# Gated masked cross-attention plus gated feed-forward with ternary weights

A Trainium2 kernel in raw Bass, and a series of changes to it. Each change is traced through the code, then its result is given.

The kernel handles batches in groups of `GB` = 4, and each `stretch` runs the feed-forward of one group `F` beside the attention of the next group `A`, in `SLOTS` slots that PE, ACT, the vector engine and Pool each walk in their own program order. PE does all transposes and matmuls into eight PSUM banks (`Tb`, `Sb`, `Rb`, `Ub`). ACT copies high parts out and applies Exp and Tanh, the vector engine does normalisation, softmax pieces, residuals and low parts, Pool does bias, `rstd` and `context_low`, and SP issues the DMAs. The prologue and the first full stretch also turn w1, w3 and w2 into transposed ternary tiles through `weights`, `total`, `mean_of`, `clip` and `put_tiles`. Only semaphore counts such as `nb(G, k)` and `nh(G, c)` order the engines, and a `Tb` or `Ub` bank is reused after the count named by `t_released` or `u_released`, or by `wait_put` for the w1 and w3 tiles.

## The inputs

The reference program's inputs, by name, type and shape:

~~~text
x: float32 [32, 100, 512]
ctx_2048: float32 [32, 361, 512]
mask_BxS2_bk0: bool [32, 361]
g_xattn: float32 [1]
g_ffn: float32 [1]
L0_ffn_w1: float32 [1365, 512]
L0_ffn_w3: float32 [1365, 512]
L0_ffn_w2: float32 [512, 1365]
~~~

## The kernel

This version passes the check below.

~~~python
import concourse.bass as bass
from concourse import mybir
from contextlib import ExitStack
class Group:
    def __init__(self, g, parity, half, first=False):
        self.g, self.parity, self.half, self.first = g, parity, half, first
def static_group(g):
    return Group(g, g % 2, g // 2, g == 0)
def gated_block(nc, x, ctx_in, mask, g_xattn, g_ffn, w1, w3, w2, out):
    fp32, fp32r, fp16 = mybir.dt.float32, mybir.dt.float32r, mybir.dt.float16
    u8 = mybir.dt.uint8
    ALU = mybir.AluOpType
    ACT = mybir.ActivationFunctionType
    AX = mybir.AxisListType
    B, S, D = x.shape
    M = ctx_in.shape[1]
    H = w1.shape[0]
    P = 128
    DC = D // P
    MC = -(-M // P)
    MR = M - (MC - 1) * P
    HC = -(-H // P)
    HR = H - (HC - 1) * P
    HP = HC * P
    GB = 4
    NG = B // GB
    NT = GB * S
    EPS = 1e-5
    XS = 1024.0
    GS = 0.125
    NEG = -1e30
    SCALE = float(D) ** -0.5
    N_W = float(H * D)
    MAGIC = 1.5 * 2 ** 23
    MP = M + M % 2
    N_CONSTS = 9
    HSLOTS = 2 * HC
    YSLOTS = 2 * DC
    SLOTS = HSLOTS + YSLOTS
    BASE = [2, 8, 15, 21]
    STEPS = [("x1T", 0), ("cT0", 0), ("cT1", 1), ("cT2", 1), ("cT3", 2), ("scores", 3), ("PT", 5),
             ("readout", 6), ("x2T", 8)]
    CN, SMAX, SEXP, X1, LN2 = 1, 3, 4, 6, 7
    T_STEPS = ("x1T", "cT0", "cT1", "cT2", "cT3", "PT", "x2T")
    NTB = 2
    NUB = 4
    def steps_at(s):
        return [(k, name) for k in range(GB) for name, off in STEPS if BASE[k] + off == s]
    T_ORDER = [(k, name) for s in range(SLOTS) for k, name in steps_at(s) if name in T_STEPS]
    assert len(T_ORDER) == GB * len(T_STEPS) and len(T_ORDER) % NTB == 0
    U_ORDER = [(kind, c) for c in range(HC) for kind in ("u1", "u3")]
    U_ORDER += [("yT", c) for c in range(DC)] + [("out", k) for k in range(GB)]
    assert 2 * len(U_ORDER) % NUB == 0
    HQ = 4
    W2_TILES = [(d, q) for d in range(DC) for q in range(-(-HC // HQ))]
    W2_SUM, W2_TOTAL = [1, 2, 3, 4], 6
    W2_QUANT = [7, 9, 13, 18]
    W2_PUT = [(11, 0, 4), (15, 4, 8), (20, 8, 12)]
    assert W2_PUT[-1][2] == len(W2_TILES) and W2_PUT[-1][0] < HSLOTS and all((b - a) % NUB == 0 for _, a, b in W2_PUT)
    W13_SUM, W13_ROUND, W13_PUT = [6, 14], [7, 16], [12, 20]
    U_ORDER0 = []
    for n, tile in enumerate(U_ORDER):
        U_ORDER0.append(tile)
        U_ORDER0 += [("w2", t) for s, a, b in W2_PUT if s == n for t in range(a, b)]
    N_W13 = 2 * HC
    ctx = ExitStack()
    with ctx:
        def sb(name, shape, dt=fp32):
            return ctx.enter_context(nc.sbuf_tensor(name, shape, dt))
        def sem(name):
            return ctx.enter_context(nc.semaphore(name))
        x_in = [sb(f"x_in{k}", [S, D]) for k in range(GB)]
        c_in = [sb(f"c_in{i}", [P, MC, D]) for i in range(2)]
        mask_in = [sb(f"mask_in{p}", [S, GB * M], u8) for p in range(2)]
        bias = [sb(f"bias{i}", [S, M]) for i in range(2)]
        xh1 = [sb(f"xh1_{i}", [S, D]) for i in range(2)]
        xT1 = [sb(f"xT1_{part}", [P, DC, S], fp32r) for part in ("hi", "lo")]
        cT = [sb(f"cT_{part}", [P, DC, MP], fp32r) for part in ("hi", "lo")]
        cn = [sb(f"cn_{part}", [P, MC, D], fp32r) for part in ("hi", "lo")]
        probT = [sb(f"probT_{part}", [P, MC, S], fp32r) for part in ("hi", "lo")]
        score = [sb(f"score_{i}", [S, M]) for i in range(2)]
        prob = [sb(f"prob_{i}", [S, MC * P]) for i in range(2)]
        xh2 = [sb(f"xh2_{i}", [S, D]) for i in range(2)]
        x1 = [[sb(f"x1_{p}{k}", [S, D]) for k in range(GB)] for p in range(2)]
        x2hi = [sb(f"x2hi{p}", [P, DC, NT], fp16) for p in range(2)]
        x2lo = [sb(f"x2lo{p}", [P, DC, NT], fp16) for p in range(2)]
        st1 = [sb(f"st1_{i}", [S, 6]) for i in range(2)]
        mv1 = [sb(f"mv1_{i}", [S, 2]) for i in range(2)]
        rs1 = [sb(f"rs1_{i}", [S, 2]) for i in range(2)]
        st2 = [sb(f"st2_{i}", [S, 6]) for i in range(2)]
        mv2 = [sb(f"mv2_{i}", [S, 2]) for i in range(2)]
        rs2 = [sb(f"rs2_{i}", [S, 2]) for i in range(2)]
        smax = [sb(f"smax_{i}", [S, 1]) for i in range(2)]
        nmax = [sb(f"nmax_{i}", [S, 1]) for i in range(2)]
        gate = [sb(f"gate_{i}", [S, 1]) for i in range(2)]
        rsum = [sb(f"rsum_{i}", [S, 1]) for i in range(2)]
        rinv = [sb(f"rinv_{i}", [S, 1]) for i in range(2)]
        alpha = [sb(f"alpha_{i}", [S, 1]) for i in range(2)]
        region = [sb("region0", [P, HC * D]), sb("region1", [P, max(6 * NT + DC * NT + GB * D, HC * D)])]
        wraw = [region[i][:, 0:HC * D] for i in range(2)]
        parts = region[0][:, 0:HC * NT].bitcast(fp16).rearrange("p (a c t) -> p a c t", a=2, t=NT)
        ghi, glo = parts[:, 0, :, :], parts[:, 1, :, :]
        work = region[1]
        th, au, gf = [[work[:, (2 * n + i) * NT:(2 * n + i + 1) * NT] for i in range(2)] for n in range(3)]
        yT = work[:, 6 * NT:(6 + DC) * NT].rearrange("p (c t) -> p c t", t=NT)
        fin = [work[0:S, (6 + DC) * NT + k * D:(6 + DC) * NT + (k + 1) * D] for k in range(GB)]
        w2raw = [sb(f"w2raw{i}", [P, HP]) for i in range(2)]
        w1T = sb("w1T", [P, DC, HP], fp16)
        w3T = sb("w3T", [P, DC, HP], fp16)
        w2T = sb("w2T", [P, HC, D], fp16)
        asum = sb("asum", [P, 2 * HC + DC])
        magic = sb("magic", [P, 2])
        inv = sb("inv", [P, 3])
        tot = sb("tot", [P, 3])
        half = sb("half", [P, 3])
        ident = sb("ident", [P, P])
        ones = sb("ones", [P, P])
        power = sb("power", [P, 1])
        gates = sb("gates", [P, 2])
        tgates = sb("tgates", [P, 2])
        c_tanh = sb("c_tanh", [P, 1])
        beta = sb("beta", [P, 1])
        btmp = sb("btmp", [P, 2])
        def bank(name):
            return ctx.enter_context(nc.psum_tensor(name, [P, 512], fp32))
        Tb = [bank(f"Tb{i}") for i in range(NTB)]
        Sb = bank("Sb")
        Rb = bank("Rb")
        Ub = [bank(f"Ub{i}") for i in range(NUB)]
        x_loaded = [sem(f"x_loaded{k}") for k in range(GB)]
        c_loaded = [sem(f"c_loaded{i}") for i in range(2)]
        mask_loaded = [sem(f"mask_loaded{p}") for p in range(2)]
        w_loaded = [sem(f"w_loaded{n}") for n in range(2)]
        w2_loaded = [sem(f"w2_loaded{i}") for i in range(2)]
        gates_loaded = sem("gates_loaded")
        stored = [sem(f"stored{k}") for k in range(GB)]
        cpad_ready = sem("cpad_ready")
        consts_ready = sem("consts_ready")
        wpad_ready = sem("wpad_ready")
        setup_done = sem("setup_done")
        setup_chain = sem("setup_chain")
        tanh_ready = sem("tanh_ready")
        asum_ready = sem("asum_ready")
        tot_ready = sem("tot_ready")
        tot_read = sem("tot_read")
        inv_ready = sem("inv_ready")
        rounded = sem("rounded")
        wq_ready = sem("wq_ready")
        wt_ready = sem("wt_ready")
        wt_act = sem("wt_act")
        wt_dve = sem("wt_dve")
        coef_ready = sem("coef_ready")
        bias_ready = sem("bias_ready")
        stats1 = sem("stats1")
        rstd1 = sem("rstd1")
        xh1_ready = sem("xh1_ready")
        t_ready = sem("t_ready")
        xT1_ready = sem("xT1_ready")
        xT1lo_ready = sem("xT1lo_ready")
        cT_ready = sem("cT_ready")
        cTlo_ready = sem("cTlo_ready")
        cn_ready = sem("cn_ready")
        cnlo_ready = sem("cnlo_ready")
        scores_ready = sem("scores_ready")
        masked_ready = sem("masked_ready")
        nmax_ready = sem("nmax_ready")
        gate_ready = sem("gate_ready")
        prob_ready = sem("prob_ready")
        rinv_ready = sem("rinv_ready")
        alpha_ready = sem("alpha_ready")
        probT_ready = sem("probT_ready")
        probTlo_ready = sem("probTlo_ready")
        readout_ready = sem("readout_ready")
        x1_ready = sem("x1_ready")
        stats2 = sem("stats2")
        rstd2 = sem("rstd2")
        xh2_ready = sem("xh2_ready")
        x2hi_ready = sem("x2hi_ready")
        x2lo_ready = sem("x2lo_ready")
        ln_chain = sem("ln_chain")
        u1_ready = sem("u1_ready")
        u3_ready = sem("u3_ready")
        th_ready = sem("th_ready")
        au_ready = sem("au_ready")
        gf_ready = sem("gf_ready")
        ghi_ready = sem("ghi_ready")
        glo_ready = sem("glo_ready")
        yps_ready = sem("yps_ready")
        yT_ready = sem("yT_ready")
        out_ready = sem("out_ready")
        fin_ready = sem("fin_ready")
        block = ctx.enter_context(nc.Block())
        def nb(G, k):
            return G.g * GB + (k + 1)
        def nh(G, c):
            return G.g * HC + (c + 1)
        def nt(G, pos):
            return G.g * len(T_ORDER) + (pos + 1)
        def t_released(G, k, name):
            if name == "x1T":
                return xT1lo_ready, nb(G, k)
            if name.startswith("cT"):
                return cTlo_ready, (G.g * GB + k) * DC + int(name[2]) + 1
            if name == "PT":
                return probTlo_ready, nb(G, k)
            return x2lo_ready, nb(G, k)
        def wait_alone(eng, *waits):
            values = [v if isinstance(v, int) else eng.to_reg(v) for _, v in waits]
            eng.wait_ge(setup_done, 1)
            for (semaphore, _), value in zip(waits, values):
                eng.wait_ge(semaphore, value)
        def before(G):
            return Group(G.g - 1, 1 - G.parity, None)
        def wait_t_bank(eng, G, pos):
            if pos >= NTB:
                eng.wait_ge(*t_released(G, *T_ORDER[pos - NTB]))
            elif not G.first:
                eng.wait_ge(*t_released(before(G), *T_ORDER[pos - NTB]))
        def u_order(G):
            return U_ORDER0 if G.first else U_ORDER
        def u_released(G, kind, c):
            if kind == "w2":
                t = N_W13 + c
                return (wt_act if t % 2 == 0 else wt_dve), t // 2 + 1
            if kind == "u1":
                return au_ready, nh(G, c)
            if kind == "u3":
                return gf_ready, nh(G, c)
            if kind == "yT":
                return yT_ready, G.g * DC + (c + 1)
            return fin_ready, nb(G, c)
        def wait_u_bank(eng, G, pos):
            if pos >= NUB:
                eng.wait_ge(*u_released(G, *u_order(G)[pos - NUB]))
            elif not G.first:
                eng.wait_ge(*u_released(before(G), *U_ORDER[pos - NUB]))
        def wait_put(eng, n_tiles):
            eng.wait_ge(wt_act, (n_tiles + 1) // 2)
            if n_tiles >= 2:
                eng.wait_ge(wt_dve, n_tiles // 2)
        def t_bank(k, name):
            return Tb[T_ORDER.index((k, name)) % NTB]
        def u_bank(G, kind, c):
            return Ub[(u_order(G).index((kind, c)) + len(U_ORDER) * G.parity) % NUB]
        def put_tiles(eng, first, end, engine_parity):
            for t in range(first, end):
                if t % 2 != engine_parity:
                    continue
                eng.wait_ge(wt_ready, t + 1)
                if t < N_W13:
                    n, c = t // HC, t % HC
                    src = Ub[t % NUB][:, 0:DC * P].rearrange("p (c h) -> p c h", h=P)
                    dst = (w1T, w3T)[n][:, :, c * P:(c + 1) * P]
                else:
                    d, q = W2_TILES[t - N_W13]
                    h = min(HC - q * HQ, HQ)
                    src = u_bank(static_group(0), "w2", t - N_W13)[:, 0:h * P].rearrange("p (c h) -> p c h", h=P)
                    dst = w2T[:, q * HQ:q * HQ + h, d * P:(d + 1) * P]
                if engine_parity == 0:
                    eng.activation(dst, src, ACT.Identity, bias=magic[:, 1:2]).then_inc(wt_act, 1)
                else:
                    eng.tensor_scalar(dst, src, MAGIC, None, ALU.subtract).then_inc(wt_dve, 1)
        def w_rows(w):
            return w[0:(HC - 1) * P, :].rearrange("(c p) d -> p c d", p=P)
        @block.sync
        def _(sp):
            def load_x(G, k):
                b = G.g * GB + k
                if not G.first:
                    sp.wait_ge(x1_ready, nb(G, k) - GB)
                sp.dma_start(x_in[k][:, :], x[bass.ds(b, 1), :, :].rearrange("a s d -> (a s) d")).then_inc(x_loaded[k], 16)
            def load_context(G, k):
                i, b = k % 2, G.g * GB + k
                if k >= 2 or not G.first:
                    was, kw = (G, k - 2) if k >= 2 else (before(G), k + 2)
                    wait_alone(sp, (cnlo_ready, nb(G, k) - 2), (t_ready, nt(was, T_ORDER.index((kw, "cT3")))))
                src = ctx_in[bass.ds(b, 1), :, :].rearrange("a m d -> (a m) d")
                sp.dma_start(c_in[i][:, 0:MC - 1, :],
                             src[0:(MC - 1) * P, :].rearrange("(c p) d -> p c d", p=P)).then_inc(c_loaded[i], 16)
                sp.dma_start(c_in[i][0:MR, MC - 1, :], src[(MC - 1) * P:M, :]).then_inc(c_loaded[i], 16)
            def load_mask(G):
                b = G.g * GB
                rows = mask[bass.ds(b, GB), :].rearrange("(a b) m -> a (b m)", a=1)
                sp.dma_start(mask_in[G.parity][:, :], rows.broadcast_to([S, GB * M])).then_inc(mask_loaded[G.parity], 16)
            def store_batch(G, k):
                b = G.g * GB + k
                sp.wait_ge(fin_ready, nb(G, k))
                sp.dma_start(out[bass.ds(b, 1), :, :].rearrange("a s d -> (a s) d"), fin[k]).then_inc(stored[k], 16)
            first = static_group(0)
            def load_w13(n):
                sp.wait_ge(wpad_ready, n + 1)
                dst = wraw[n].rearrange("p (c d) -> p c d", d=D)
                w = (w1, w3)[n]
                sp.dma_start(dst[:, 0:HC - 1, :], w_rows(w)).then_inc(w_loaded[n], 16)
                sp.dma_start(dst[0:HR, HC - 1, :], w[(HC - 1) * P:H, :]).then_inc(w_loaded[n], 16)
            load_x(first, 0)
            load_mask(first)
            sp.dma_start(gates[:, 0:1], g_xattn.rearrange("(a b) -> a b", a=1).broadcast_to([P, 1])).then_inc(gates_loaded, 16)
            sp.dma_start(gates[:, 1:2], g_ffn.rearrange("(a b) -> a b", a=1).broadcast_to([P, 1])).then_inc(gates_loaded, 16)
            sp.wait_ge(cpad_ready, 2)
            load_context(first, 0)
            load_w13(0)
            load_x(first, 1)
            load_context(first, 1)
            load_w13(1)
            load_x(first, 2)
            load_x(first, 3)
            def load_w2(n):
                if n < 2:
                    sp.wait_ge(wpad_ready, 3 + n)
                elif n < 2 + DC:
                    sp.wait_ge(asum_ready, 2 + n - 1)
                else:
                    sp.wait_ge(wt_ready, N_W13 + (n - DC - 1) * (len(W2_TILES) // DC))
                d = n % DC
                sp.dma_start(w2raw[n % 2][:, 0:H], w2[d * P:(d + 1) * P, :]).then_inc(w2_loaded[n % 2], 16)
            def stretch(F, A, last=False):
                if A is not None:
                    nxt = Group(A.g + 1, 1 - A.parity, None)
                    if not last:
                        if not A.first:
                            sp.wait_ge(bias_ready, A.g * GB)
                        load_mask(nxt)
                    for k in range(GB):
                        if F is not None and F.first and k == 2:
                            load_w2(DC + 3)
                        if k < 2:
                            load_context(A, k + 2)
                        elif not last:
                            load_context(nxt, k - 2)
                        if F is not None and F.first and k == 1:
                            load_w2(DC + 2)
                        if not last:
                            load_x(nxt, k)
                if F is not None:
                    for k in range(GB):
                        store_batch(F, k)
            stretch(None, static_group(0))
            for n in range(DC + 2):
                load_w2(n)
            stretch(static_group(0), static_group(1))
            with nc.Fori(0, (NG - 2) // 2 - 1, engines=[sp.engine], hint_back_edge=True) as j:
                stretch(Group(j * 2 + 1, 1, j), Group(j * 2 + 2, 0, j + 1))
                stretch(Group(j * 2 + 2, 0, j + 1), Group(j * 2 + 3, 1, j + 1))
            stretch(static_group(NG - 3), static_group(NG - 2))
            stretch(static_group(NG - 2), static_group(NG - 1), last=True)
            stretch(static_group(NG - 1), None)
            for k in range(GB):
                sp.wait_ge(stored[k], 16 * NG)
        @block.gpsimd
        def _(pool):
            for i in range(2):
                pool.memset(c_in[i][:, MC - 1, :], 0.0).then_inc(cpad_ready, 1)
            for n in range(2):
                pool.memset(wraw[n][:, (HC - 1) * D:HC * D], 0.0).then_inc(wpad_ready, 1)
            for i in range(2):
                pool.memset(w2raw[i][:, H:HP], 0.0).then_inc(wpad_ready, 1)
            pool.memset(ident[:, :], 0.0).then_inc(setup_done, 1)
            pool.wait_ge(setup_done, 1)
            pool.affine_select(out=ident[:, :], in_=ident[:, :], compare_op=ALU.not_equal, fill=1.0, base=0,
                               pattern=[[-1, P]], channel_multiplier=1).then_inc(consts_ready, 1)
            pool.memset(power[:, :], -0.5).then_inc(consts_ready, 1)
            pool.memset(ones[:, :], 1.0).then_inc(consts_ready, 1)
            pool.memset(magic[:, 0:1], MAGIC).then_inc(consts_ready, 1)
            pool.memset(magic[:, 1:2], -MAGIC).then_inc(consts_ready, 1)
            for i in range(2):
                pool.memset(prob[i][:, M:MC * P], 0.0).then_inc(consts_ready, 1)
                pool.memset(cT[i][:, :, M:MP].bitcast(fp32), 0.0).then_inc(consts_ready, 1)
            pool.wait_ge(consts_ready, N_CONSTS)
            def bias_of(G, k):
                used = [(masked_ready, nb(G, k) - 2)] if k >= 2 or not G.first else []
                wait_alone(pool, (mask_loaded[G.parity], (G.half + 1) * 16), *used)
                pool.tensor_scalar(bias[k % 2][:, :], mask_in[G.parity][:, k * M:(k + 1) * M], -NEG, NEG,
                                   ALU.mult, ALU.add).then_inc(bias_ready, 1)
            def context_low(G, k):
                pool.wait_ge(cn_ready, nb(G, k))
                pool.tensor_tensor(cn[1][:, :, :], c_in[k % 2][:, :, :], cn[0][:, :, :].bitcast(fp32), ALU.subtract)\
                    .then_inc(cnlo_ready, 1)
            def rstd(G, k, which):
                i = k % 2
                mv, rs = (mv1, rs1) if which == 1 else (mv2, rs2)
                pool.wait_ge(stats1 if which == 1 else stats2, nb(G, k))
                pool.tensor_tensor(rs[i][:, 0:1], mv[i][:, 1:2], power[0:S, :], ALU.pow)\
                    .then_inc(rstd1 if which == 1 else rstd2, 1)
            def stretch(F, A):
                for s in range(SLOTS):
                    for k in range(GB):
                        if s == BASE[k] - 2:
                            rstd(A, k, 1)
                            bias_of(A, k)
                        if s == BASE[k] + CN:
                            context_low(A, k)
                        if s == BASE[k] + X1:
                            rstd(A, k, 2)
            stretch(None, static_group(0))
            stretch(static_group(0), static_group(1))
            with nc.Fori(0, (NG - 2) // 2, engines=[pool.engine], hint_back_edge=True) as j:
                stretch(None, Group(j * 2 + 2, 0, j + 1))
                stretch(None, Group(j * 2 + 3, 1, j + 1))
        @block.scalar
        def _(act):
            act.wait_ge(gates_loaded, 32)
            act.activation(tgates[:, :], gates[:, :], ACT.Tanh).then_inc(tanh_ready, 1)
            def read_t(G, k, name):
                src = t_bank(k, name)
                if name == "x1T" and (k or not G.first):
                    act.wait_ge(scores_ready, nb(G, k) - 1)
                act.wait_ge(t_ready, nt(G, T_ORDER.index((k, name))))
                if name == "x1T":
                    act.activation(xT1[0][:, :, :], src[:, 0:DC * S].rearrange("p (c s) -> p c s", s=S), ACT.Copy)\
                        .then_inc(xT1_ready, 1)
                elif name.startswith("cT"):
                    act.activation(cT[0][:, int(name[2]), 0:M], src[:, 0:M], ACT.Copy).then_inc(cT_ready, 1)
                elif name == "PT":
                    act.activation(probT[0][:, :, :], src[:, 0:MC * S].rearrange("p (c s) -> p c s", s=S), ACT.Copy)\
                        .then_inc(probT_ready, 1)
                else:
                    act.activation(x2hi[G.parity][:, :, k * S:(k + 1) * S],
                                   src[:, 0:DC * S].rearrange("p (c s) -> p c s", s=S), ACT.Copy, scale=XS)\
                        .then_inc(x2hi_ready, 1)
            def context_high(G, k):
                act.wait_ge(c_loaded[k % 2], (G.g * (GB // 2) + k // 2 + 1) * 32)
                if k or not G.first:
                    act.wait_ge(readout_ready, nb(G, k) - 1)
                act.activation(cn[0][:, :, :], c_in[k % 2][:, :, :], ACT.Copy).then_inc(cn_ready, 1)
            def softmax_exp(G, k):
                i = k % 2
                act.wait_ge(nmax_ready, nb(G, k))
                act.activation(prob[i][:, 0:M], score[i][:, :], ACT.Exp, bias=nmax[i][:, :], scale=SCALE,
                               accum_out=rsum[i][:, :]).then_inc(prob_ready, 1)
            def gate_tanh(G, c):
                act.wait_ge(u1_ready, nh(G, c))
                act.activation(th[c % 2], u_bank(G, "u1", c)[:, 0:NT], ACT.Tanh, scale=c_tanh[:, :])\
                    .then_inc(th_ready, 1)
            def high_part(G, c):
                act.wait_ge(gf_ready, nh(G, c))
                act.activation(ghi[:, c, :], gf[c % 2], ACT.Copy).then_inc(ghi_ready, 1)
            def read_y(G, c):
                act.wait_ge(yps_ready, G.g * DC + (c + 1))
                act.activation(yT[:, c, :], u_bank(G, "yT", c)[:, 0:NT], ACT.Copy).then_inc(yT_ready, 1)
            def round_weights(n, raw, loaded, value):
                act.wait_ge(inv_ready, min(n, 2) + 1)
                if value is not None:
                    act.wait_ge(loaded, value)
                act.activation(raw, raw, ACT.Identity, scale=inv[:, min(n, 2):min(n, 2) + 1], bias=magic[:, 0:1])\
                    .then_inc(rounded, 1)
            def weights(F, A, s):
                if F is None and A.first:
                    for n in range(2):
                        if s == W13_ROUND[n]:
                            round_weights(n, wraw[n], None, None)
                        if s == W13_PUT[n]:
                            put_tiles(act, n * HC, (n + 1) * HC, 0)
                if F is not None and F.first:
                    for d in range(DC):
                        if s == W2_QUANT[d]:
                            round_weights(2 + d, w2raw[d % 2][:, :], w2_loaded[d % 2], (d // 2 + 3) * 16)
                    for at, a, b in W2_PUT:
                        if s == at + 1:
                            put_tiles(act, N_W13 + a, N_W13 + b, 0)
            def stretch(F, A):
                for s in range(SLOTS):
                    if F is not None and s < HSLOTS and s % 2 == 1:
                        gate_tanh(F, s // 2)
                    if A is not None:
                        for k, name in steps_at(s):
                            if name in T_STEPS:
                                read_t(A, k, name)
                        for k in range(GB):
                            if s == BASE[k] + CN:
                                context_high(A, k)
                            if s == BASE[k] + SEXP:
                                softmax_exp(A, k)
                    weights(F, A, s)
                    if F is not None:
                        if 2 <= s <= HSLOTS and s % 2 == 0:
                            high_part(F, s // 2 - 1)
                        if s > HSLOTS and (s - HSLOTS) % 2 == 0:
                            read_y(F, (s - HSLOTS) // 2 - 1)
                if F is not None:
                    read_y(F, DC - 1)
            act.wait_ge(consts_ready, N_CONSTS)
            stretch(None, static_group(0))
            act.wait_ge(coef_ready, 1)
            stretch(static_group(0), static_group(1))
            with nc.Fori(0, (NG - 2) // 2, engines=[act.engine], hint_back_edge=True) as j:
                a = Group(j * 2 + 1, 1, j)
                b = Group(j * 2 + 2, 0, j + 1)
                c = Group(j * 2 + 3, 1, j + 1)
                stretch(a, b)
                stretch(b, c)
            stretch(static_group(NG - 1), None)
        @block.vector
        def _(dve):
            chained = [0]
            def link(ins):
                chained[0] += 1
                ins.then_inc(setup_chain, 1)
                dve.wait_ge(setup_chain, chained[0])
            LN_ORDER = sorted([(BASE[k] - 2, k, 1) for k in range(GB)] + [(BASE[k] + X1, k, 2) for k in range(GB)])
            def stats(G, k, which):
                i = k % 2
                at = G.g * (4 * GB) + 2 * [(q, w) for _, q, w in LN_ORDER].index((k, which))
                src, st, mv = (x_in[k], st1[i], mv1[i]) if which == 1 else (x1[G.parity][k], st2[i], mv2[i])
                if which == 1:
                    dve.wait_ge(x_loaded[k], (G.g + 1) * 16)
                else:
                    dve.wait_ge(x1_ready, nb(G, k))
                dve.bn_stats(st[:, :], src[:, :]).then_inc(ln_chain, 1)
                wait_alone(dve, (ln_chain, at + 1))
                dve.bn_aggr(mv[:, :], st[:, :]).then_inc(ln_chain, 1)
                dve.wait_ge(ln_chain, at + 2)
                dve.tensor_scalar(mv[:, 1:2], mv[:, 1:2], EPS, None, ALU.add)\
                    .then_inc(stats1 if which == 1 else stats2, 1)
            def normalise(G, k, which):
                i = k % 2
                if which == 1:
                    src, mv, rs, dst, ready, done = x_in[k], mv1[i], rs1[i], xh1[i], rstd1, xh1_ready
                else:
                    src, mv, rs, dst, ready, done = x1[G.parity][k], mv2[i], rs2[i], xh2[i], rstd2, xh2_ready
                dve.wait_ge(ready, nb(G, k))
                dve.tensor_scalar(dst[:, :], src[:, :], mv[:, 0:1], rs[:, 0:1], ALU.subtract, ALU.mult)\
                    .then_inc(done, 1)
            def masked_max(G, k):
                i = k % 2
                wait_alone(dve, (scores_ready, nb(G, k)), (bias_ready, nb(G, k)))
                dve.tensor_tensor_reduce(out=score[i][:, :], in0=Sb[0:S, 0:M], in1=bias[i][:, :], scale=1.0, scalar=-3e38,
                                         op0=ALU.add, op1=ALU.max, accum_out=smax[i][:, :]).then_inc(masked_ready, 1)
                dve.wait_ge(masked_ready, nb(G, k))
                dve.tensor_scalar(nmax[i][:, :], smax[i][:, :], -SCALE, None, ALU.mult).then_inc(nmax_ready, 1)
                dve.tensor_scalar(gate[i][:, :], smax[i][:, :], 0.5 * NEG, tgates[0:S, 0:1], ALU.is_gt, ALU.mult)\
                    .then_inc(gate_ready, 1)
            def first_residual(G, k):
                i = k % 2
                dve.wait_ge(prob_ready, nb(G, k))
                dve.reciprocal(rinv[i][:, :], rsum[i][:, :]).then_inc(rinv_ready, 1)
                dve.wait_ge(rinv_ready, nb(G, k))
                dve.wait_ge(gate_ready, nb(G, k))
                dve.tensor_tensor(alpha[i][:, :], rinv[i][:, :], gate[i][:, :], ALU.mult).then_inc(alpha_ready, 1)
                dve.wait_ge(alpha_ready, nb(G, k))
                dve.wait_ge(readout_ready, nb(G, k))
                dve.scalar_tensor_tensor(x1[G.parity][k][:, :], Rb[0:S, :], alpha[i][:, :], x_in[k][:, :],
                                         ALU.mult, ALU.add).then_inc(x1_ready, 1)
            def x2_low(G, k):
                dve.wait_ge(x2hi_ready, nb(G, k))
                dve.scalar_tensor_tensor(x2lo[G.parity][:, :, k * S:(k + 1) * S],
                                         t_bank(k, "x2T")[:, 0:DC * S].rearrange("p (c s) -> p c s", s=S), XS,
                                         x2hi[G.parity][:, :, k * S:(k + 1) * S], ALU.mult, ALU.subtract)\
                    .then_inc(x2lo_ready, 1)
            def low(G, k, name):
                src = t_bank(k, name)
                if name == "x1T":
                    dve.wait_ge(xT1_ready, nb(G, k))
                    dve.tensor_tensor(xT1[1][:, :, :], src[:, 0:DC * S].rearrange("p (c s) -> p c s", s=S),
                                      xT1[0][:, :, :].bitcast(fp32), ALU.subtract).then_inc(xT1lo_ready, 1)
                elif name.startswith("cT"):
                    d = int(name[2])
                    dve.wait_ge(cT_ready, (G.g * GB + k) * DC + d + 1)
                    dve.tensor_tensor(cT[1][:, d, 0:M], src[:, 0:M], cT[0][:, d, 0:M].bitcast(fp32), ALU.subtract)\
                        .then_inc(cTlo_ready, 1)
                elif name == "PT":
                    dve.wait_ge(probT_ready, nb(G, k))
                    dve.tensor_tensor(probT[1][:, :, :], src[:, 0:MC * S].rearrange("p (c s) -> p c s", s=S),
                                      probT[0][:, :, :].bitcast(fp32), ALU.subtract).then_inc(probTlo_ready, 1)
            def silu_part(G, c):
                dve.wait_ge(th_ready, nh(G, c))
                dve.scalar_tensor_tensor(au[c % 2], th[c % 2], 1.0, u_bank(G, "u1", c)[:, 0:NT],
                                         ALU.add, ALU.mult).then_inc(au_ready, 1)
            def gated(G, c):
                dve.wait_ge(au_ready, nh(G, c))
                dve.wait_ge(u3_ready, nh(G, c))
                dve.scalar_tensor_tensor(gf[c % 2], au[c % 2], GS / (2 * XS * XS),
                                         u_bank(G, "u3", c)[:, 0:NT], ALU.mult, ALU.mult).then_inc(gf_ready, 1)
            def low_part(G, c):
                dve.wait_ge(ghi_ready, nh(G, c))
                dve.tensor_tensor(glo[:, c, :], gf[c % 2], ghi[:, c, :], ALU.subtract).then_inc(glo_ready, 1)
            def second_residual(G, k):
                dve.wait_ge(out_ready, nb(G, k))
                if not G.first:
                    dve.wait_ge(stored[k], G.g * 16)
                dve.scalar_tensor_tensor(fin[k], u_bank(G, "out", k)[0:S, :], beta[0:S, :],
                                         x1[G.parity][k][:, :], ALU.mult, ALU.add).then_inc(fin_ready, 1)
            def mean_of(n):
                dve.wait_ge(tot_ready, n + 1)
                cols = HC if n < 2 else DC
                dve.tensor_reduce(tot[:, n:n + 1], Sb[:, MP:MP + cols], AX.X, ALU.add).then_inc(tot_read, 1)
                dve.wait_ge(tot_read, n + 1)
                link(dve.reciprocal(half[:, n:n + 1], tot[:, n:n + 1]))
                dve.tensor_scalar(inv[:, n:n + 1], half[:, n:n + 1], N_W, None, ALU.mult).then_inc(inv_ready, 1)
                dve.wait_ge(inv_ready, n + 1)
                link(dve.tensor_scalar(half[:, n:n + 1], tot[:, n:n + 1], 1.0 / N_W, 0.5, ALU.mult, ALU.mult))
                if n == 0:
                    dve.tensor_scalar(c_tanh[:, :], half[:, 0:1], 1.0 / XS, None, ALU.mult).then_inc(coef_ready, 1)
                if n == 2:
                    link(dve.tensor_tensor(btmp[:, 0:1], half[:, 0:1], half[:, 1:2], ALU.mult))
                    link(dve.tensor_tensor(btmp[:, 1:2], btmp[:, 0:1], half[:, 2:3], ALU.mult))
                    link(dve.tensor_scalar(beta[:, :], btmp[:, 1:2], tgates[:, 1:2], 8.0 / GS, ALU.mult, ALU.mult))
            def clip(n, raw):
                dve.wait_ge(rounded, n + 1)
                dve.tensor_scalar(raw, raw, MAGIC + 1.0, MAGIC - 1.0, ALU.min, ALU.max).then_inc(wq_ready, 1)
            def weights(F, A, s):
                if F is None and A.first:
                    for n in range(2):
                        if s == W13_SUM[n]:
                            dve.wait_ge(w_loaded[n], 32)
                            dve.tensor_reduce(asum[:, n * HC:(n + 1) * HC], wraw[n].rearrange("p (c d) -> p c d", c=HC),
                                              AX.X, ALU.add, apply_absolute_value=True).then_inc(asum_ready, 1)
                        if s == W13_ROUND[n]:
                            mean_of(n)
                        if s == W13_ROUND[n] + 2:
                            clip(n, wraw[n])
                        if s == W13_PUT[n]:
                            put_tiles(dve, n * HC, (n + 1) * HC, 1)
                if F is not None and F.first:
                    for d in range(DC):
                        if s == W2_SUM[d]:
                            dve.wait_ge(w2_loaded[d % 2], (d // 2 + 1) * 16)
                            dve.tensor_reduce(asum[:, 2 * HC + d:2 * HC + d + 1], w2raw[d % 2][:, :], AX.X, ALU.add,
                                              apply_absolute_value=True).then_inc(asum_ready, 1)
                        if s == W2_QUANT[d] + 1:
                            clip(2 + d, w2raw[d % 2][:, :])
                    if s == W2_TOTAL:
                        mean_of(2)
                    for at, a, b in W2_PUT:
                        if s == at + 1:
                            put_tiles(dve, N_W13 + a, N_W13 + b, 1)
            def stretch(F, A):
                for s in range(SLOTS):
                    if F is not None and s < HSLOTS and s % 2 == 1:
                        silu_part(F, s // 2)
                    if F is not None and 2 <= s <= HSLOTS and s % 2 == 0:
                        gated(F, s // 2 - 1)
                    if F is not None and 3 <= s <= HSLOTS + 1 and s % 2 == 1:
                        low_part(F, s // 2 - 1)
                    weights(F, A, s)
                    if A is not None:
                        for k, name in steps_at(s):
                            if name == "x2T":
                                x2_low(A, k)
                            elif name in T_STEPS:
                                low(A, k, name)
                        for k in range(GB):
                            if s == BASE[k] - 2:
                                stats(A, k, 1)
                            if s == BASE[k] - 1:
                                normalise(A, k, 1)
                            if s == BASE[k] + SMAX:
                                masked_max(A, k)
                            if s == BASE[k] + X1:
                                first_residual(A, k)
                                stats(A, k, 2)
                            if s == BASE[k] + LN2:
                                normalise(A, k, 2)
                if F is not None:
                    for k in range(GB):
                        second_residual(F, k)
            dve.wait_ge(tanh_ready, 1)
            dve.wait_ge(consts_ready, N_CONSTS)
            stretch(None, static_group(0))
            stretch(static_group(0), static_group(1))
            with nc.Fori(0, (NG - 2) // 2, engines=[dve.engine], hint_back_edge=True) as j:
                a = Group(j * 2 + 1, 1, j)
                b = Group(j * 2 + 2, 0, j + 1)
                c = Group(j * 2 + 3, 1, j + 1)
                stretch(a, b)
                stretch(b, c)
            stretch(static_group(NG - 1), None)
        @block.tensor
        def _(pe):
            mrows = [P] * (MC - 1) + [MR]
            PRODUCTS = [(0, 0), (0, 1), (1, 0)]
            def totals(G, k):
                at, prev = BASE[k] + 3, BASE[k - 1] + 3 if k else -1
                if isinstance(G.g, int) and G.g == 0:
                    return [n + 1 for n in range(2) if prev <= W13_SUM[n] < at]
                if isinstance(G.g, int) and G.g == 1:
                    return [3] if prev <= W2_TOTAL < at else []
                return []
            def total(n, scored):
                pe.wait_ge(asum_ready, n + 1 if n < 2 else 2 + DC)
                pe.wait_ge(masked_ready, scored)
                cols = HC if n < 2 else DC
                pe.matmul(Sb[:, MP:MP + cols], ones[:, :], asum[:, n * HC:n * HC + cols], start=True, stop=True)\
                    .then_inc(tot_ready, 1)
            def transpose_weights(bank, pieces):
                for j, piece in enumerate(pieces):
                    last = pe.transpose(bank[:, j * P:(j + 1) * P], piece, ident[:, :])
                last.then_inc(wt_ready, 1)
            def weights(F, A, s):
                if F is None and A.first:
                    for n in range(2):
                        if s == W13_SUM[n]:
                            total(n, sum(b + 3 <= s for b in BASE))
                        if s == W13_PUT[n]:
                            pe.wait_ge(wq_ready, n + 1)
                            for t in range(n * HC, (n + 1) * HC):
                                if t >= NUB:
                                    wait_put(pe, t - NUB + 1)
                                c = t % HC
                                transpose_weights(Ub[t % NUB], [wraw[n][:, c * D + d * P:c * D + (d + 1) * P]
                                                                for d in range(DC)])
                if F is not None and F.first:
                    if s == W2_TOTAL:
                        total(2, GB + sum(b + 3 <= s for b in BASE))
                    for at, a, b in W2_PUT:
                        if s != at:
                            continue
                        for t in range(a, b):
                            d, q = W2_TILES[t]
                            pe.wait_ge(wq_ready, 2 + d + 1)
                            wait_u_bank(pe, F, U_ORDER0.index(("w2", t)))
                            transpose_weights(u_bank(F, "w2", t), [w2raw[d % 2][:, c * P:(c + 1) * P]
                                                                   for c in range(q * HQ, min(HC, (q + 1) * HQ))])
            def attention_step(G, k, name):
                i = k % 2
                if name in T_STEPS:
                    pos = T_ORDER.index((k, name))
                    dst = t_bank(k, name)
                    wait_t_bank(pe, G, pos)
                if name == "x1T":
                    pe.wait_ge(xh1_ready, nb(G, k))
                    for c in range(DC):
                        last = pe.transpose(dst[:, c * S:(c + 1) * S], xh1[i][:, c * P:(c + 1) * P], ident[0:S, 0:S])
                    last.then_inc(t_ready, 1)
                elif name.startswith("cT"):
                    d = int(name[2])
                    if d == 0:
                        pe.wait_ge(c_loaded[i], (G.g * (GB // 2) + k // 2 + 1) * 32)
                    for m, rows in enumerate(mrows):
                        last = pe.transpose(dst[:, m * P:m * P + rows], c_in[i][0:rows, m, d * P:(d + 1) * P],
                                            ident[0:rows, 0:rows])
                    last.then_inc(t_ready, 1)
                elif name == "scores":
                    pe.wait_ge(xT1lo_ready, nb(G, k))
                    pe.wait_ge(cTlo_ready, nb(G, k) * DC)
                    if k or not G.first:
                        pe.wait_ge(masked_ready, nb(G, k) - 1)
                    for n in totals(G, k):
                        pe.wait_ge(tot_read, n)
                    terms = [(c, a, b) for c in range(DC) for a, b in PRODUCTS]
                    for c, a, b in terms:
                        last = pe.matmul(Sb[0:S, 0:MP], xT1[a][:, c, :], cT[b][:, c, :],
                                         start=(c, a, b) == terms[0], stop=(c, a, b) == terms[-1])
                    last.then_inc(scores_ready, 1)
                elif name == "PT":
                    pe.wait_ge(prob_ready, nb(G, k))
                    for m in range(MC):
                        last = pe.transpose(dst[:, m * S:(m + 1) * S], prob[i][:, m * P:(m + 1) * P], ident[0:S, 0:S])
                    last.then_inc(t_ready, 1)
                elif name == "readout":
                    pe.wait_ge(probTlo_ready, nb(G, k))
                    pe.wait_ge(cnlo_ready, nb(G, k))
                    if k or not G.first:
                        pe.wait_ge(x1_ready, nb(G, k) - 1)
                    terms = [(m, a, b) for m in range(MC) for a, b in PRODUCTS]
                    for m, a, b in terms:
                        last = pe.matmul(Rb[0:S, :], probT[a][0:mrows[m], m, :], cn[b][0:mrows[m], m, :],
                                         start=(m, a, b) == terms[0], stop=(m, a, b) == terms[-1])
                    last.then_inc(readout_ready, 1)
                else:
                    pe.wait_ge(xh2_ready, nb(G, k))
                    for c in range(DC):
                        last = pe.transpose(dst[:, c * S:(c + 1) * S], xh2[i][:, c * P:(c + 1) * P], ident[0:S, 0:S])
                    last.then_inc(t_ready, 1)
            def project(G, s):
                c, kind = s // 2, ("u1", "u3")[s % 2]
                w, ready = (w1T, u1_ready) if kind == "u1" else (w3T, u3_ready)
                dst = u_bank(G, kind, c)
                wait_u_bank(pe, G, u_order(G).index((kind, c)))
                if s == 0:
                    pe.wait_ge(x2lo_ready, nb(G, GB - 1))
                for d in range(DC):
                    for part in (x2hi, x2lo):
                        last = pe.matmul(dst[:, 0:NT], w[:, d, c * P:(c + 1) * P], part[G.parity][:, d, :],
                                         start=d == 0 and part is x2hi, stop=d == DC - 1 and part is x2lo)
                last.then_inc(ready, 1)
            def down(G, s):
                d, part = (s - HSLOTS) // 2, (s - HSLOTS) % 2
                dst = u_bank(G, "yT", d)
                mid = (HC + 1) // 2
                if G.first and s == HSLOTS:
                    wait_put(pe, N_W13 + len(W2_TILES))
                if part == 0:
                    wait_u_bank(pe, G, u_order(G).index(("yT", d)))
                for c in range(0, mid) if part == 0 else range(mid, HC):
                    if d == 0:
                        pe.wait_ge(glo_ready, nh(G, c))
                    for g in (ghi, glo):
                        last = pe.matmul(dst[:, 0:NT], w2T[:, c, d * P:(d + 1) * P], g[:, c, :],
                                         start=c == 0 and g is ghi, stop=c == HC - 1 and g is glo)
                if part == 1:
                    last.then_inc(yps_ready, 1)
            def output(G, k):
                wait_u_bank(pe, G, u_order(G).index(("out", k)))
                if k == 0:
                    pe.wait_ge(yT_ready, (G.g + 1) * DC)
                dst = u_bank(G, "out", k)
                for d in range(DC):
                    last = pe.transpose(dst[0:S, d * P:(d + 1) * P], yT[:, d, k * S:(k + 1) * S], ident[:, :])
                last.then_inc(out_ready, 1)
            def stretch(F, A):
                for s in range(SLOTS):
                    if A is not None:
                        for k, name in steps_at(s):
                            attention_step(A, k, name)
                    if F is not None:
                        if s < HSLOTS:
                            project(F, s)
                        else:
                            down(F, s)
                    weights(F, A, s)
                if F is not None:
                    for k in range(GB):
                        output(F, k)
            pe.wait_ge(consts_ready, N_CONSTS)
            stretch(None, static_group(0))
            wait_put(pe, N_W13)
            stretch(static_group(0), static_group(1))
            with nc.Fori(0, (NG - 2) // 2, engines=[pe.engine], hint_back_edge=True) as j:
                a = Group(j * 2 + 1, 1, j)
                b = Group(j * 2 + 2, 0, j + 1)
                c = Group(j * 2 + 3, 1, j + 1)
                stretch(a, b)
                stretch(b, c)
            stretch(static_group(NG - 1), None)
_INS = ["x", "ctx_2048", "mask_BxS2_bk0", "g_xattn", "g_ffn", "L0_ffn_w1", "L0_ffn_w3", "L0_ffn_w2"]
def kernel(**inputs):
    import numpy as _np
    import concourse.bacc as _bacc
    from concourse import mybir as _mybir
    from concourse.bass_utils import run_bass_kernel_spmd as _run
    nc = _bacc.Bacc("TRN2", target_bir_lowering=False, num_devices=1)
    arrays, args = {}, []
    for name in _INS:
        a = _np.ascontiguousarray(inputs[name])
        arrays[f"in_{name}_dram"] = a
        args.append(nc.dram_tensor(f"in_{name}_dram", a.shape, _mybir.dt.from_np(a.dtype), kind="ExternalInput").ap())
    shape = inputs["x"].shape
    args.append(nc.dram_tensor("out_0_dram", shape, _mybir.dt.float32, kind="ExternalOutput").ap())
    gated_block(nc, *args)
    r = _run(nc, [arrays], core_ids=[0])
    return r.results[0]["out_0_dram"]
~~~

## The check

Each version is built for the chip and then run in the instruction-level simulator with its race detector on. The run must end, and the outputs must be finite and agree with the reference within bounds. A version can fail by a data race (a PSUM bank conflict among them), a semaphore race, a deadlock, NaN or inf, wrong values, a read of memory that it has not written, or a refusal by the build. The simulator fills memory that was never written with NaN and refuses most reads of bytes that still belong to an earlier tile.

## Change 1, to the kernel above

~~~diff
--- before.py
+++ after.py
@@ -37,10 +37,10 @@
     HSLOTS = 2 * HC
     YSLOTS = 2 * DC
     SLOTS = HSLOTS + YSLOTS
-    BASE = [2, 8, 15, 21]
-    STEPS = [("x1T", 0), ("cT0", 0), ("cT1", 1), ("cT2", 1), ("cT3", 2), ("scores", 3), ("PT", 5),
-             ("readout", 6), ("x2T", 8)]
-    CN, SMAX, SEXP, X1, LN2 = 1, 3, 4, 6, 7
+    BASE = [2, 8, 14, 19]
+    STEPS = [("x1T", 0), ("cT0", 0), ("cT1", 1), ("cT2", 1), ("cT3", 2), ("scores", 4), ("PT", 6),
+             ("readout", 8), ("x2T", 10)]
+    CN, SMAX, SEXP, X1, LN2 = 3, 4, 5, 8, 9
     T_STEPS = ("x1T", "cT0", "cT1", "cT2", "cT3", "PT", "x2T")
     NTB = 2
     NUB = 4
@@ -372,6 +372,9 @@
                 wait_alone(pool, (mask_loaded[G.parity], (G.half + 1) * 16), *used)
                 pool.tensor_scalar(bias[k % 2][:, :], mask_in[G.parity][:, k * M:(k + 1) * M], -NEG, NEG,
                                    ALU.mult, ALU.add).then_inc(bias_ready, 1)
+            def low_part(G, c):
+                pool.wait_ge(ghi_ready, nh(G, c))
+                pool.tensor_tensor(glo[:, c, :], gf[c % 2], ghi[:, c, :], ALU.subtract).then_inc(glo_ready, 1)
             def context_low(G, k):
                 pool.wait_ge(cn_ready, nb(G, k))
                 pool.tensor_tensor(cn[1][:, :, :], c_in[k % 2][:, :, :], cn[0][:, :, :].bitcast(fp32), ALU.subtract)\
@@ -384,19 +387,23 @@
                     .then_inc(rstd1 if which == 1 else rstd2, 1)
             def stretch(F, A):
                 for s in range(SLOTS):
-                    for k in range(GB):
-                        if s == BASE[k] - 2:
-                            rstd(A, k, 1)
-                            bias_of(A, k)
-                        if s == BASE[k] + CN:
-                            context_low(A, k)
-                        if s == BASE[k] + X1:
-                            rstd(A, k, 2)
+                    if F is not None and 3 <= s <= HSLOTS + 1 and s % 2 == 1:
+                        low_part(F, s // 2 - 1)
+                    if A is not None:
+                        for k in range(GB):
+                            if s == BASE[k] - 2:
+                                rstd(A, k, 1)
+                                bias_of(A, k)
+                            if s == BASE[k] + CN:
+                                context_low(A, k)
+                            if s == BASE[k] + X1:
+                                rstd(A, k, 2)
             stretch(None, static_group(0))
             stretch(static_group(0), static_group(1))
             with nc.Fori(0, (NG - 2) // 2, engines=[pool.engine], hint_back_edge=True) as j:
-                stretch(None, Group(j * 2 + 2, 0, j + 1))
-                stretch(None, Group(j * 2 + 3, 1, j + 1))
+                stretch(Group(j * 2 + 1, 1, j), Group(j * 2 + 2, 0, j + 1))
+                stretch(Group(j * 2 + 2, 0, j + 1), Group(j * 2 + 3, 1, j + 1))
+            stretch(static_group(NG - 1), None)
         @block.scalar
         def _(act):
             act.wait_ge(gates_loaded, 32)
@@ -569,11 +576,10 @@
             def gated(G, c):
                 dve.wait_ge(au_ready, nh(G, c))
                 dve.wait_ge(u3_ready, nh(G, c))
+                if c >= 2:
+                    dve.wait_ge(glo_ready, nh(G, c) - 2)
                 dve.scalar_tensor_tensor(gf[c % 2], au[c % 2], GS / (2 * XS * XS),
                                          u_bank(G, "u3", c)[:, 0:NT], ALU.mult, ALU.mult).then_inc(gf_ready, 1)
-            def low_part(G, c):
-                dve.wait_ge(ghi_ready, nh(G, c))
-                dve.tensor_tensor(glo[:, c, :], gf[c % 2], ghi[:, c, :], ALU.subtract).then_inc(glo_ready, 1)
             def second_residual(G, k):
                 dve.wait_ge(out_ready, nb(G, k))
                 if not G.first:
@@ -630,9 +636,6 @@
                         silu_part(F, s // 2)
                     if F is not None and 2 <= s <= HSLOTS and s % 2 == 0:
                         gated(F, s // 2 - 1)
-                    if F is not None and 3 <= s <= HSLOTS + 1 and s % 2 == 1:
-                        low_part(F, s // 2 - 1)
-                    weights(F, A, s)
                     if A is not None:
                         for k, name in steps_at(s):
                             if name == "x2T":
@@ -651,6 +654,7 @@
                                 stats(A, k, 2)
                             if s == BASE[k] + LN2:
                                 normalise(A, k, 2)
+                    weights(F, A, s)
                 if F is not None:
                     for k in range(GB):
                         second_residual(F, k)
@@ -670,7 +674,7 @@
             mrows = [P] * (MC - 1) + [MR]
             PRODUCTS = [(0, 0), (0, 1), (1, 0)]
             def totals(G, k):
-                at, prev = BASE[k] + 3, BASE[k - 1] + 3 if k else -1
+                at, prev = BASE[k] + SMAX, BASE[k - 1] + SMAX if k else -1
                 if isinstance(G.g, int) and G.g == 0:
                     return [n + 1 for n in range(2) if prev <= W13_SUM[n] < at]
                 if isinstance(G.g, int) and G.g == 1:
@@ -690,7 +694,7 @@
                 if F is None and A.first:
                     for n in range(2):
                         if s == W13_SUM[n]:
-                            total(n, sum(b + 3 <= s for b in BASE))
+                            total(n, sum(b + SMAX <= s for b in BASE))
                         if s == W13_PUT[n]:
                             pe.wait_ge(wq_ready, n + 1)
                             for t in range(n * HC, (n + 1) * HC):
@@ -701,7 +705,7 @@
                                                                 for d in range(DC)])
                 if F is not None and F.first:
                     if s == W2_TOTAL:
-                        total(2, GB + sum(b + 3 <= s for b in BASE))
+                        total(2, GB + sum(b + SMAX <= s for b in BASE))
                     for at, a, b in W2_PUT:
                         if s != at:
                             continue
~~~

The change retimes the attention steps through BASE, STEPS and the stage offsets, moves `low_part` from the vector engine to Pool, and calls the vector `weights` after the attention steps. Two things are to be checked: whether `gated` rewrites `gf[c % 2]` only after Pool's `low_part` has read it, across groups too, and whether the engines' new slot orders leave no circular wait.

For `c >= 2`, `gated` waits for `glo_ready` at `nh(G, c) - 2`, the count of chunk `c - 2`, and Pool's `low_part` itself waited for `ghi_ready`, so both readers are finished. Chunks 0 and 1 have no such wait, but after group 0 the vector engine first passed the previous group's `second_residual`. Its `out_ready` follows `yT_ready`, `yps_ready` and the `glo_ready` waits in `down` through chunk `HC - 1`. No old read of `gf` remains.

In slot 6, `total` waits for `masked_ready` 1 in the prologue and 5 one stretch later. `masked_max` for batch 0 is now in that slot, and the vector engine issues it before `weights`, where `mean_of(2)` awaits `tot_ready` 3. In slot 22, `context_high` for batch 3 awaits batch 2's `readout`, PE's first step there. PE's w2 tiles 3, 7 and 11 look one slot ahead, to `gated(5)`, `gated(7)` and `silu_part(10)`. Those head vector slots 12, 16 and 21 and need from PE only `project` results issued before the tiles; the `glo_ready` counts of the two `gated` calls come from Pool slots 9 and 13. Other waits name earlier slots or earlier calls of the same slot, so no circle closes.

Verdict: it passes the check.

Result: the version passed the check.

## Change 2, on top of change 1

~~~diff
--- before.py
+++ after.py
@@ -636,6 +636,7 @@
                         silu_part(F, s // 2)
                     if F is not None and 2 <= s <= HSLOTS and s % 2 == 0:
                         gated(F, s // 2 - 1)
+                    weights(F, A, s)
                     if A is not None:
                         for k, name in steps_at(s):
                             if name == "x2T":
~~~

The change adds a call of `weights(F, A, s)` before the attention steps in each slot of the vector `stretch`, whose call after them stays. Two things are to be checked: whether each `put_tiles` copy on the vector engine finds its own tile in its `Ub` bank, and whether the counts of `asum_ready`, `inv_ready` and `wq_ready` match what the other engines wait for.

In prologue slot 12 the first call copies the odd tiles of w1, tile 9 among them, and so has waited for `wt_ready` 10. The second call starts again at tile 1, whose `Ub[1]` now holds tile 9, so chunk 1 of `w1T` would receive chunk 9. That place is broken, but only from slot 12 on.

Slot 6 comes earlier. The first call's `tensor_reduce` writes `asum[:, 0:HC]` and sets `asum_ready` to 1. Then `masked_max` for batch 0, in this slot since `BASE[0] + SMAX` is 6, sets `masked_ready` to 1. Those are the two counts `total(0)` awaits, so PE's matmul reads `asum`. The vector engine goes on through `stats` for batch 1 to the second call and writes `asum[:, 0:HC]` again behind `w_loaded[0]` 32, already met. Its last wait on PE was `scores_ready` 1, before `total(0)` in PE's order. The write races with the read, and `asum_ready` stands at 2 with no w3 sum made.

One stretch later, `mean_of(2)` ahead of `masked_max` would also close a circle with `total(2)`, which needs `masked_ready` 5.

Verdict: it fails with a data race.

Result: the version failed with a data race.

~~~text
RaceCondition: Single-core race (core 0)
WRITE(asum) without proper synchronization with prior op READ(asum) which is PE instruction #29, but this WRITE is only synchronized with PE instructions through #28.
Prior Instruction I-3215 :  PE Matmult wait:S[masked_ready]>=1 out=[dt.float32@Sb_set+362:[[512, 128], [1, 11]]] in=[dt.float32@asum_set:[[26, 128], [1, 11]], dt.float32@ones_set:[[128, 128], [1, 128]]] start_tensor_calc=True stop_tensor_calc=True tile_size=(128, 128) tile_position=(0, 0)  update:S[tot_ready]++1
Current Instruction I-1727 : DVE TensorReduce wait:S[w_loaded0]>=32 out=[dt.float32@asum_set:[[26, 128], [1, 11]]] in=[dt.float32@region0_set:[[5632, 128], [512, 11], [1, 512]]] op=AluOpType.add axis=AxisListType.X apply_absolute_value=True  update:S[asum_ready]++1
~~~

## Change 3, to the kernel above

~~~diff
--- before.py
+++ after.py
@@ -456,7 +456,7 @@
                         if s == W2_QUANT[d]:
                             round_weights(2 + d, w2raw[d % 2][:, :], w2_loaded[d % 2], (d // 2 + 3) * 16)
                     for at, a, b in W2_PUT:
-                        if s == at + 1:
+                        if s == at:
                             put_tiles(act, N_W13 + a, N_W13 + b, 0)
             def stretch(F, A):
                 for s in range(SLOTS):
@@ -622,7 +622,7 @@
                     if s == W2_TOTAL:
                         mean_of(2)
                     for at, a, b in W2_PUT:
-                        if s == at + 1:
+                        if s == at:
                             put_tiles(dve, N_W13 + a, N_W13 + b, 1)
             def stretch(F, A):
                 for s in range(SLOTS):
@@ -651,6 +651,8 @@
                                 stats(A, k, 2)
                             if s == BASE[k] + LN2:
                                 normalise(A, k, 2)
+                            if s == BASE[k] + LN2 + 1:
+                                x2_low(A, k)
                 if F is not None:
                     for k in range(GB):
                         second_residual(F, k)
~~~

The change runs the w2 `put_tiles` of ACT and the vector engine at slot `at` instead of `at + 1`, and adds an `x2_low` call at slot `BASE[k] + LN2 + 1`. Two things are to be checked: whether the awaited `wt_ready` counts depend only on work both engines issue before `put_tiles`, and whether `x2lo_ready` rises once per batch, as `nb(G, k)` assumes.

W2 tile 3 stands at position 15 of `U_ORDER0`, so PE in slot 11 waits for the release of position 11, `("u3", 5)`, which is `gf_ready` 6. The vector engine raises that in `gated(5)`, slot 12. Tile 3 is odd, so it is the vector engine's copy, and `put_tiles` now awaits it in slot 11, ahead of `gated(5)`. PE and the vector engine would wait on each other. This circle lies in the first stretch with a feed-forward; the prologue comes before it.

`BASE[k] + LN2 + 1` is `BASE[k] + 8`, the slot where the `x2T` step already calls `x2_low`. In prologue slot 10 the vector engine writes `x2lo[0][:, :, 0:S]`, runs `low` for batch 1's `cT3`, then calls `x2_low(A, 0)` again on the same slice. The second call's only wait, `x2hi_ready` 1, was met before the first write, and no wait on `x2lo_ready` stands between. The Trainium skill's page on VectorE says the drain between its ops is no data-visibility fence, so the two writes of `x2lo[0]` are unordered. `x2lo_ready` also rises twice per batch.

Verdict: it fails with a data race.

Result: the version failed with a data race.

~~~text
RaceCondition: Single-core race (core 0)
WRITE(x2lo0) without proper synchronization with prior op WRITE(x2lo0) which is DVE instruction #37, but this WRITE is only synchronized with DVE instructions through #36.
Prior Instruction I-1630 : DVE TensorScalarPtr wait:S[x2hi_ready]>=1 out=[dt.float16@x2lo0_set:[[1600, 128], [400, 4], [1, 100]]] in=[dt.float32@Tb0_set:[[512, 128], [1, 400]], 1024, dt.float16@x2hi0_set:[[1600, 128], [400, 4], [1, 100]]] op0=AluOpType.mult reverse0=False op1=AluOpType.subtract reverse1=False apply_transpose=False is_tensor_scalar_addr=False is_scalar_tensor_tensor=True is_tensor_tensor_scan=False negate_second_output=False  update:S[x2lo_ready]++1
[cut]
~~~

## Change 4, to the kernel above

~~~diff
--- before.py
+++ after.py
@@ -456,7 +456,7 @@
                         if s == W2_QUANT[d]:
                             round_weights(2 + d, w2raw[d % 2][:, :], w2_loaded[d % 2], (d // 2 + 3) * 16)
                     for at, a, b in W2_PUT:
-                        if s == at + 1:
+                        if s == at:
                             put_tiles(act, N_W13 + a, N_W13 + b, 0)
             def stretch(F, A):
                 for s in range(SLOTS):
~~~

The change runs ACT's share of the w2 `put_tiles` at slot `at` instead of `at + 1`, leaving the vector engine's share where it was. Two things are to be checked: whether `wait_u_bank` still keeps each `Ub` bank until its tile is copied out, and whether every `wt_ready` count ACT awaits at slot `at` can be reached without work ACT issues later.

`u_released` maps a w2 tile to `wt_act` or `wt_dve` at `t // 2 + 1`, by the parity of `t`. ACT still copies even tiles in the same order, each behind `wt_ready` at `t + 1`, and each copy adds 1 to `wt_act`. `project(12)`, at position 16, thus still waits for w2 tile 0's copy at position 12, and position 17 for tile 1's `wt_dve`. No bank is given up before its copy.

ACT awaits tiles 0 and 2 in slot 11, 4 and 6 in slot 15, 8 and 10 in slot 20. Tile 2 needs `("u1", 5)`, so `au_ready` 6 from `silu_part(5)`, first in vector slot 11; its `th_ready` 6 comes from `gate_tanh(5)`, which ACT issues before `weights` in that slot. Tile 6 needs `silu_part(7)` in slot 15 in the same manner. Tile 10 needs `gf_ready` 10 from `gated(9)`, first in vector slot 20. Tiles 3, 7 and 11 depend on later slots, but they are odd and PE transposes each after the even tiles. `clip` for each `d` ran a slot or more earlier. ACT waits on nothing it issues later.

Verdict: it passes the check.

Result: the version passed the check.

## Change 5, on top of change 1

~~~diff
--- before.py
+++ after.py
@@ -576,10 +576,11 @@
             def gated(G, c):
                 dve.wait_ge(au_ready, nh(G, c))
                 dve.wait_ge(u3_ready, nh(G, c))
-                if c >= 2:
-                    dve.wait_ge(glo_ready, nh(G, c) - 2)
                 dve.scalar_tensor_tensor(gf[c % 2], au[c % 2], GS / (2 * XS * XS),
                                          u_bank(G, "u3", c)[:, 0:NT], ALU.mult, ALU.mult).then_inc(gf_ready, 1)
+            def low_part(G, c):
+                dve.wait_ge(ghi_ready, nh(G, c))
+                dve.tensor_tensor(glo[:, c, :], gf[c % 2], ghi[:, c, :], ALU.subtract).then_inc(glo_ready, 1)
             def second_residual(G, k):
                 dve.wait_ge(out_ready, nb(G, k))
                 if not G.first:
~~~

The change removes the `glo_ready` wait from the vector engine's `gated` and defines a `low_part` among the vector functions, leaving Pool's `low_part` and its calls. Two things are to be checked: whether `glo_ready` rises exactly once per chunk, and whether the waits left before `gated` order its write of `gf[c % 2]` after the reads of chunk `c - 2` by `high_part` and `low_part`.

Pool's `stretch` calls `low_part` at odd `s` from 3 to `HSLOTS + 1`, which is `HC` calls a group with one increment each. The vector `stretch` has no call of the new `low_part`. `glo_ready` therefore rises once per chunk, and `down` may trust `nh(G, c)`.

In group 0, `gated(2)` stands first in even slot 6 and writes `gf[0]`. Chunk 0 there is read by ACT's `high_part(0)` in slot 2 and Pool's `low_part(0)` in slot 3. The waits left are `au_ready` 3 and `u3_ready` 3. The first rests on `th_ready` 3, which ACT raises in `gate_tanh(2)`, behind `high_part(0)` on its strict FIFO queue. The second rests on PE, whose bank wait for `("u3", 2)` asks only `gf_ready` 1. Neither passes through Pool's `low_part`.

The last Pool count the vector engine awaited is `rstd1`, in slot 1; `bias_ready` comes in `masked_max`, later in slot 6. On Pool, `low_part(0)` follows that `rstd`. Nothing orders its read of `gf[0]`, a slice of `region[1]`, before the write, so a late Pool would subtract from chunk 2's values.

Verdict: it fails with a data race.

Result: the version failed with a data race.

~~~text
RaceCondition: Single-core race (core 0)
WRITE(region1) without proper synchronization with prior op READ(region1) which is Pool instruction #40, but this WRITE is only synchronized with Pool instructions through #38.
Prior Instruction I-582 :  PL TensorTensor wait:S[ghi_ready]>=1 out=[dt.float16@region0_set+4400:[[11264, 128], [1, 400]]] in=[dt.float32@region1_set+1600:[[6048, 128], [1, 400]], dt.float16@region0_set:[[11264, 128], [1, 400]]] op=AluOpType.subtract  update:S[glo_ready]++1
[cut]
~~~
